# A change to a kernel

A Trainium2 kernel in raw Bass. Each change is traced through the code before it is run; then its result is given, and at the end why.

## The inputs

From the reference program:

~~~python
kernel_name = 'mk_lm_tower_d1_tok_ids256_r4_1c4cf9'
~~~

The reference program's inputs, by name, type and shape:

~~~text
x: int32 [8, 256]
L0_tok_byte_embed: float32 [64, 32]
L0_tok_channel_embed: float32 [4, 32]
L0_tok_start_token: float32 [32]
L0_tok_in_w: float32 [64, 32]
L0_tok_in_b: float32 [64]
L0_tok_conv_w: float32 [6, 64, 64, 3]
L0_tok_conv_b: float32 [6, 64]
L0_tok_pw_w: float32 [6, 64, 64]
L0_tok_pw_b: float32 [6, 64]
L0_tok_out1_w: float32 [64, 64]
L0_tok_out1_b: float32 [64]
L0_tok_out2_w: float32 [64, 64]
L0_tok_out2_b: float32 [64]
L0_attn_Q: float32 [8, 64, 64]
L0_attn_E: float32 [8, 64, 64]
L0_ffn_ln1_w: float32 [64]
L0_ffn_ln2_w: float32 [64]
L0_ffn_wq: float32 [64, 64]
L0_ffn_wk: float32 [32, 64]
L0_ffn_wv: float32 [32, 64]
L0_ffn_wo: float32 [64, 64]
L0_ffn_router_w: float32 [8, 64]
L0_ffn_w1: float32 [8, 170, 64]
L0_ffn_w2: float32 [8, 64, 170]
L0_ffn_w3: float32 [8, 170, 64]
~~~

## The kernel

This version passes the check below. Parts that the changes do not touch are left out, as marked.

~~~python
import concourse.bass as bass
from concourse import mybir
from contextlib import ExitStack
import numpy as np
B, T, C, V, EMB = 8, 256, 64, 64, 32
LAYERS, TAPS, PAD = 6, 3, 64
HEADS = 8
NH, NKV, HD = 4, 2, 16
NE, HID, MAIN = 8, 170, 128
REM = HID - MAIN
PAIRS, TILES, P = 4, 16, 128
RC = 3
# ... lines 13 to 18 left out
ATT_SCALE, FFN_SCALE, HH_SCALE = 64.0, 16.0, 4.0
def tower(nc, x, tcn_w, tcn_b, out2_b, emb, in_b, attn_q, attn_e, qkv_w, wo_t, ln1, ln2, router,
          w1m, w1r, w3m, w3r, w2m, w2r, cos_t, sin_t, out):
    f32, f16, bf16, i32 = mybir.dt.float32, mybir.dt.float16, mybir.dt.bfloat16, mybir.dt.int32
# ... lines 23 to 27 left out
    with ctx:
        def sb(name, shape, dt=f32):
            return ctx.enter_context(nc.sbuf_tensor(name, shape, dt))
        def sem(name):
            return ctx.enter_context(nc.semaphore(name))
        banks = ctx.enter_context(nc.psum_tensor("bank", [P, 8, 512], f32))
        bank = [banks[:, i, :] for i in range(8)]
# ... lines 35 to 56 left out
        identf = sb("identf", [P, P])
        ident16 = sb("ident16", [P, P], f16)
        identb = sb("identb", [P, P], bf16)
        trimul = sb("trimul", [P, 64])
# ... lines 61 to 65 left out
        h = sb("h", [P, TILES, V])
        cen = sb("cen", [P, 2, 4, V])
# ... lines 68 to 83 stand in the diff
        hh = shared[:, 0:RING * 512].rearrange("p (j c) -> p j c", j=RING)
        hhx = shared[:, RING * 512:RING * 512 + CH * 512].bitcast(f16) \
            .rearrange("p (j w c) -> p j w c", j=CH, w=2)
        qT = sb("qT", [P, 2, 4, 512])
        oT = sb("oT", [P, 2, 4, P])
        oTx = sb("oTx", [P, 2, 2, 4, P], f16)
        ewx = sb("ewx", [P, 2, 4, C], f16)
# ... lines 91 to 95 left out
        WOH = 2 * C + 2
# ... lines 97 to 102 left out
        rot = sb("rot", [P, 4, 96])
        qst = sb("qst", [P, 2, 4, 6, 6, HD], bf16)
# ... lines 105 to 131 left out
        x2 = idx[:, :, :].rearrange("p a b -> p (a b)").bitcast(f32).rearrange("p (g c) -> p g c", c=C)
# ... lines 133 to 142 left out
        names = ["ld_tok", "ld_emb", "ld_tcn0", "ld_tcn1", "ld_lns", "ld_attn", "ld_ffn", "ld_w1", "ld_w3", "ld_w2", "stored", "wlow_ready", "high_cast", "lns_ready",
                 "gchain", "consts", "memz", "bd_zero", "vchain", "embc_ready", "table_ps", "table_ready",
# ... lines 145 to 153 stand in the diff
                 "rexp_ready", "gate_ready", "a_ps", "b_ps", "sil_ready", "hh_ready", "w2_ps", "mix_ready",
# ... lines 155 to 161 stand in the diff
        GATE_STEPS = ((3, 4, 6), (14, 15, 16), (25, 26, 27), (30, 31, 34))
        ROUTE_BANK = ((1, 0), (1, 0), (2, 256), (2, 288))
        A_BANK, B_BANK, DOWN_BANK, SUM_BANK, LAST_BANK = (0, 4), (3, 5), (6, 1), 2, (0, 7)
# ... lines 165 to 226 left out
        def _(pool):
            n = [0]
            def link(ins):
                n[0] += 1
                ins.then_inc(S["gchain"], 1)
                pool.wait_ge(S["gchain"], n[0])
            made = [0]
            def const(ins):
                made[0] += 1
                ins.then_inc(S["consts"], 1)
                pool.wait_ge(S["consts"], made[0])
# ... lines 238 to 267 left out
            for half in range(2):
                q = slice(64 * half, 64 * half + 64)
                const(nc.gpsimd.affine_select(out=trimul[q, :], in_=trimul[q, :], compare_op=ALU.is_ge, fill=0.0, base=0,
# ... lines 271 to 279 stand in the diff
                const(nc.gpsimd.affine_select(out=m[:, :, :], in_=m[:, :, :], compare_op=ALU.is_ge, fill=NEG, base=0,
# ... lines 281 to 290 left out
            def split(dst, src, ready):
                link(nc.gpsimd.tensor_copy(dst[:, :, 0, :], src))
                nc.gpsimd.tensor_tensor(dst[:, :, 1, :], src, dst[:, :, 0, :], ALU.subtract).then_inc(S[ready], 1)
# ... lines 294 to 300 left out
            def first_split(p):
# ... lines 302 to 308 stand in the diff
                nc.gpsimd.tensor_tensor(h[:, g4, :], L[:, g4, :], stat[:, 1, g4].unsqueeze(2)
                                        .to_broadcast([P, 4, V]), ALU.subtract).then_inc(S["h_ready"], 1)
            def variance2_root(p):
                inverse_root(12, 11, p, "var2_ready", "rstd2_ready")
# ... lines 313 to 318 left out
            def square2_root(p):
                inverse_root(6, 5, p, "q1_ready", "rinv_ready")
            def second_split(p):
                pool.wait_ge(S["hr_ready"], p + 1)
                if p:
                    pool.wait_ge(S["trh_ps"], p)
                split(shlB[:, :, :, :], hrB[:, :, :], "hsplit_ready")
            def third_root(p):
                inverse_root(8, 7, p, "ss_ready", "r2_ready")
            def third_split(p):
# ... lines 329 to 335 stand in the diff
                link(nc.gpsimd.tensor_tensor(m[:, :, 0:2, :], m[:, :, 0:2, :], m[:, :, 2:4, :], ALU.add))
# ... lines 337 to 344 left out
            def low_part(u):
# ... lines 346 to 348 left out
                    pool.wait_ge(S["w2_ps"], 16 * (n_ - 1) + 4 * FREED[i] + 4)
# ... lines 350 to 370 stand in the diff
                qk = rq[:, :, 0:96]
# ... lines 372 to 405 left out
            def pair_copies(p):
                d_ = qst[:, p % 2, :, :, :, :]
                q_, k_ = slice(0, 4), slice(4, 6)
# ... lines 409 to 413 left out
            def low_rows(g):
                pool.wait_ge(S["o_high"], g + 1)
                nc.gpsimd.tensor_tensor(oTx[:, g % 2, 1, :, :], oT[:, g % 2, :, :], oTx[:, g % 2, 0, :, :],
                                        ALU.subtract).then_inc(S["o_low"], 1)
                pool.wait_ge(S["o_low"], g + 1)
            for g in range(TILES):
                p, s = g // 4, g % 4
                if g:
# ... lines 422 to 440 stand in the diff
            pair_parts(2)
            second_split(3)
# ... lines 443 to 472 left out
        def _(act):
# ... lines 474 to 533 left out
            def exponentials(p):
                act.wait_ge(S["lsub_ready"], p + 1)
                if p >= 2:
# ... lines 537 to 590 stand in the diff
                    act.wait_ge(S["e_ps"], g - 1)
                nc.scalar.copy(oTx[:, g % 2, 0, :, :], oT[:, g % 2, :, :]).then_inc(S["o_high"], 1)
            def h_rows(p):
                act.wait_ge(S["trh_ps"], p + 1)
                nc.scalar.copy(hTs[:, 4 * p:4 * p + 4, :].rearrange("p a b -> p (a b)"),
                               bank[QKV_BANK[p]][:, 0:256].bitcast(f16)).then_inc(S["hTs_ready"], 1)
            def stacked(g):
# ... lines 598 to 603 stand in the diff
            q_out(0, 2)
            q_out(0, 3)
            outer_out(0)
            exponentials(0)
# ... lines 608 to 636 stand in the diff
                act.wait_ge(S["p2_ps"], 3 * b + u + 1)
# ... lines 638 to 718 left out
        def _(dve):
            n = [0]
            def link(ins):
                n[0] += 1
                ins.then_inc(S["vchain"], 1)
                dve.wait_ge(S["vchain"], n[0])
# ... lines 725 to 800 left out
            def bc4(ap):
                return ap.unsqueeze(2).to_broadcast([P, 4, V])
# ... lines 803 to 824 left out
            def ln0_b(p):
                centre(p, L[:, 4 * p:4 * p + 4, :], cen[:, p % 2], sqr[:, p % 2], 3, "var_ready")
# ... lines 827 to 830 left out
            def ln0_c(p):
                g4 = slice(4 * p, 4 * p + 4)
# ... lines 833 to 859 stand in the diff
                if p:
                    dve.wait_ge(S["hr_ready"], p)
# ... lines 862 to 886 left out
            def ln2_c(p):
                g4 = slice(4 * p, 4 * p + 4)
                dve.wait_ge(S["rstd2_ready"], p + 1)
                link(V_.tensor_tensor(xf[:, g4, :], cenB[:, :, :], bc4(stat[:, 12, g4]), ALU.mult))
                link(V_.tensor_tensor(stat[:, 10, g4], stat[:, 12, g4], stat[:, 12, g4], ALU.mult))
                link(V_.tensor_tensor(stat[:, 10, g4], stat[:, 10, g4], stat[:, 9, g4], ALU.mult))
                V_.tensor_scalar(stat[:, 5, g4], stat[:, 10, g4], 1.0 / V, 1e-6, ALU.mult, ALU.add) \
                    .then_inc(S["q1_ready"], 1)
            def ln2_d(p):
                g4 = slice(4 * p, 4 * p + 4)
                dve.wait_ge(S["rinv_ready"], p + 1)
                if p:
                    dve.wait_ge(S["hsplit_ready"], p)
                V_.tensor_tensor(hrB[:, :, :], xf[:, g4, :], bc4(stat[:, 6, g4]), ALU.mult) \
                    .then_inc(S["hr_ready"], 1)
            def rotary(p):
                dve.wait_ge(S["qkv_ps"], p + 1)
                if p == 2:
                    dve.wait_ge(S["parts1_ready"], 6)
                src = bank[QKV_BANK[p]][:, :].rearrange("p (a c) -> p a c", a=4)
                qk = src[:, :, 0:96]
                for d in range(2):
                    def half(ap, k):
# ... lines 910 to 943 stand in the diff
# ... lines 944 to 946 left out
            dve.wait_ge(S["logits_read"], 1)
            ln0_b(0)
            ln0_a(0)
# ... lines 950 to 957 stand in the diff
            ln0_a(1)
            ln0_b(1)
# ... lines 960 to 972 stand in the diff
                if g == 6:
# ... lines 974 to 1003 stand in the diff
                d_ = nms[:, b % 2, :, 0:3 * NH].rearrange("p a (n k) -> p a n k", k=3)
# ... lines 1005 to 1016 left out
            def shares(b):
# ... lines 1018 to 1020 left out
                for half, b_ in enumerate((2, 7)):
                    heads = slice(2 * half, 2 * half + 2)
# ... lines 1023 to 1035 left out
            def rms_rows(p):
                g4 = slice(4 * p, 4 * p + 4)
# ... lines 1038 to 1044 stand in the diff
            def router_rows(p, b_):
                dve.wait_ge(S["trf_ps"], p + 1)
                V_.tensor_copy(fTs[:, 4 * p:4 * p + 4, :].rearrange("p a b -> p (a b)"),
                               bank[b_][:, 0:256].bitcast(f16)).then_inc(S["fTs_ready"], 1)
# ... lines 1049 to 1209 left out
        def _(pe):
            def mm(out_, l_, r_, a, z, skip=False):
                return nc.tensor.matmul(out_, l_, r_, start=a, stop=z, skip_group_check=skip)
# ... lines 1213 to 1289 left out
            def prep(p):
                pe.wait_ge(S["s_ready"], p + 1)
                pe.wait_ge(S["consts"], 3)
# ... lines 1293 to 1383 stand in the diff
                    r = nc.tensor.transpose(b_[:, 64 * a:64 * a + 64].bitcast(f16),
                                            shlB[:, a, :, :].rearrange("p a b -> p (a b)"), ident16[:, :])
                r.then_inc(S["trh_ps"], 1)
            def qkv(p):
                pe.wait_ge(S["hTs_ready"], p + 1)
# ... lines 1389 to 1395 left out
            def stack(g):
                p = g // 4
                if p >= 2:
                    pe.wait_ge(S["parts2_ready"], 6 * (p - 1))
                elif p == 1:
# ... lines 1401 to 1409 stand in the diff
                    pe.wait_ge(S["rq_ready"], 1)
                for n_ in range(6):
                    r = nc.tensor.transpose(bank[stack_bank(g)][0:96, 64 * n_:64 * n_ + 64].bitcast(bf16),
                                            qst[:, p % 2, g % 4, n_, :, :].rearrange("p a b -> p (a b)"),
                                            identb[:, :])
                r.then_inc(S["stk_ps"], 1)
            def scores_for_max(b, u):
# ... lines 1417 to 1429 stand in the diff
                        r = mm(o[:, P * n_:P * n_ + P], qkT[:, 2 * b, n_, :], qkT[:, 2 * b, NH + n_ // 2, :],
# ... lines 1431 to 1448 left out
            def scores_shifted(b, u):
# ... lines 1450 to 1456 stand in the diff
                    pe.wait_ge(S["exp2_ready"], U - 1)
                o = bank[5 + U % 2]
# ... lines 1459 to 1473 left out
            def values(b):
                pe.wait_ge(S["exp2_ready"], 3 * b + 3)
                if b < 6:
                    pe.wait_ge(S["v_ready"], b // 2 + 1)
# ... lines 1478 to 1484 stand in the diff
                for n_ in range(NH):
                    o = bank[7][32 * n_:32 * n_ + 32, 0:T]
                    c0 = T * (n_ % 2)
# ... lines 1488 to 1491 left out
            def out_rows(b):
                pe.wait_ge(S["yT_ready"], b + 1)
# ... lines 1494 to 1500 stand in the diff
                        r = mm(bank[b_][:, WOH * a:WOH * a + WOH], yT[rows_, b % 2, P * a:P * a + P],
                               wo_sb[rows_, c0:c0 + WOH], True, True)
                r.then_inc(S["wo_ps"], 1)
            def f_transposed(p, b_):
# ... lines 1505 to 1509 left out
                elif p == 2:
                    pe.wait_ge(S["ym_ready"], TILES)
                else:
                    pe.wait_ge(S["rexp_in"], 3)
# ... lines 1514 to 1520 stand in the diff
                c_ = ROUTE_BANK[p][1]
# ... lines 1522 to 1535 left out
            outer_sums(0)
            omega(0)
# ... lines 1538 to 1567 stand in the diff
            project(TILES - 1)
# ... lines 1569 to 1730 left out
def kernel(**inputs):
# ... lines 1732 to 1751 left out
    sin_t = (_np.tile(_np.sin(ang) * sign, (1, NH + NKV)) * scale).astype(_np.float32)
# ... lines 1753 to 1759 stand in the diff
# ... lines 1760 to 1775 left out
~~~

## The check

Each version is built for the chip and then run in the instruction-level simulator with its race detector on. The run must end, and the outputs must be finite and agree with the reference within bounds. A version can fail by a data race, a semaphore race, a deadlock, NaN or inf, wrong values, a read of memory that it has not written, or a refusal by the build. The simulator fills memory that was never written with NaN and refuses most reads of bytes that still belong to an earlier tile.

## Change 1, to the kernel above

~~~diff
--- before.py
+++ after.py
@@ -68,16 +68,15 @@
         sqr = sb("sqr", [P, 2, 4, V])
         ex = sb("ex", [P, 2, 4, V])
         stat = sb("stat", [P, 16, TILES])
-        s2 = sb("s2", [P, 2, 4, 2, V])
-        shl = sb("shl", [P, 2, 4, 4, V], f16)
+        s2 = sb("s2", [P, 2, 4, V])
+        shl = sb("shl", [P, 2, 4, 2, V], f16)
         qw = sb("qw", [P, 4, P])
         qwh = sb("qwh", [P, 2, 4, P], f16)
         ew = sb("ew", [P, 4, C])
         sTs = sb("sTs", [P, TILES, P], f16)
         shared = sb("shared", [P, 12288])
-        bdT = shared[:, 0:4096].rearrange("p (n u) -> p n u", u=P)
-        bdS = shared[:, 4096:8192].rearrange("p (n u) -> p n u", u=P)
-        bdM = shared[:, 8192:11264].rearrange("p (b k u) -> p b k u", k=3, u=P)
+        sTd = shared[:, 0:1024].rearrange("p (x t) -> p x t", x=2)
+        Ms = shared[:, 1024:1792].rearrange("p (x b k u) -> p x b k u", x=2, k=3, u=C)
         om = shared[:, 11264:12288].rearrange("p (a c) -> p a c", a=2)
         rq = shared[:, 8704:9216].rearrange("p (a c) -> p a c", c=P)
         RING = 6
@@ -145,9 +144,9 @@
                  "pads_ready", "ids_ready", "ids_ps", "selb_ready", "x0_ready", "onehot_ready", "emb_ps", "x_ready", "conv_ps", "hid_ready", "out_gelu", "pw_ps", "pw_gelu",
                  "out1_ps", "logits_ps", "logits_read", "lsub_ready", "exp_ready", "lsum_ready", "ln_ready",
                  "var_ready", "rstd_ready", "s_ready", "shl0_ready", "shl_ready", "h_ready", "tr32_ps", "tr16_ps",
-                 "sTs_ready", "twice_ready", "bdT_ready", "bdS_ready", "bdS0_ready", "twice0_ready", "M_ps", "M_ready", "q_ps", "q_ready", "om_ps",
+                 "sTs_ready", "turned_ready", "M_ps", "M_ready", "q_ps", "q_ready", "om_ps",
                  "om_ready", "o_ps", "o_ready", "o_high", "o_low", "e_ps", "h2_ready", "cen3_ready", "var2_ready", "rstd2_ready",
-                 "q1_ready", "rinv_ready", "hr_ready", "hsplit_ready", "rq_ready", "v2_ready", "parts1_ready", "copies1_ready", "trh_ps", "hTs_ready", "qkv_ps", "rope_ready",
+                 "q1_ready", "rinv_ready", "hr_ready", "hsplit_ready", "rq_ready", "v2_ready", "parts0_ready", "copies0_ready", "parts1_ready", "copies1_ready", "trh_ps", "hTs_ready", "qkv_ps", "rope_ready",
                  "parts2_ready", "v_ready", "split_ready", "stk_ps", "stk_ready", "p1_ps", "max_ready", "nms_ready",
                  "nmT_ps", "nmT_ready", "p2_ps", "exp2_ready", "y_ps", "yT_ready", "wo_ps", "x2_ready", "ym_ready",
                  "ss_ready", "r2_ready", "fs_ready", "fsplit_ready", "trf_ps", "fTs_ready", "rt_ps", "rexp_in",
@@ -155,7 +154,8 @@
                  "sum_ps", "added", "odd_mixed", "last_acc", "last_odd", "fin_ready", "wts_ready", "w1cast", "w2_scaled", "w2_cast", "hx_ready", "hi_ready", "lo_ready",
                  "wt_zero_low", "wt_zero_high"]
         S = {n: sem(n) for n in names}
-        QKV_BANK = (5, 5, 2, 1)
+        QKV_BANK = (3, 3, 7, 1)
+        QUERY_BANK = ((2, 3, 2, 3), (3, 0, 3, 0), (3, 0, 3, 0), (0, 0, 0, 1))
         STACK_B = {(1, 0): 6, (1, 1): 7, (2, 1): 8, (2, 2): 9, (3, 0): 10, (3, 1): 11, (4, 1): 12, (4, 2): 13,
                    (5, 0): 14, (5, 1): 15}
         RMS_SQUARE, RMS_ROWS = {4: 0, 5: 1, 7: 2}, {5: 0, 6: 1, 8: 2}
@@ -271,9 +271,6 @@
                                         pattern=[[1, 64]], channel_multiplier=-1))
             const(nc.gpsimd.memset(neghalf[:, :], -0.5))
             pool.wait_ge(S["onehot_ready"], PAIRS)
-            const(nc.gpsimd.memset(bdT[:, :, :], 0.0))
-            const(nc.gpsimd.memset(bdS[:, :, :], 0.0))
-            const(nc.gpsimd.memset(bdM[:, :, :, :], 0.0))
             for m in (mask_t, mask_s):
                 link(nc.gpsimd.memset(m[:, :, :], 0.0))
             for m, sgn in ((mask_t, -1), (mask_s, 1)):
@@ -302,7 +299,7 @@
                 pool.wait_ge(S["s_ready"], p + 1)
                 if p >= 2:
                     pool.wait_ge(S["M_ps"], p - 1)
-                split(shl[:, p % 2, :, 1:3, :], s2[:, p % 2, :, 0, :], "shl_ready")
+                split(shl[:, p % 2, :, :, :], s2[:, p % 2, :, :], "shl_ready")
             def first_h(p):
                 g4 = slice(4 * p, 4 * p + 4)
                 pool.wait_ge(S["ln_ready"], 1)
@@ -329,7 +326,7 @@
                 pool.wait_ge(S["fs_ready"], p + 1)
                 if p >= 2:
                     pool.wait_ge(S["trf_ps"], p - 1)
-                split(shl[:, p % 2, :, 1:3, :], s2[:, p % 2, :, 0, :], "fsplit_ready")
+                split(shl[:, p % 2, :, :, :], s2[:, p % 2, :, :], "fsplit_ready")
             def head_sum(b):
                 pool.wait_ge(S["ym_ready"], 2 * b + 2)
                 m = ym[:, b % 2, :, :, :]
@@ -350,21 +347,7 @@
                 nc.gpsimd.tensor_tensor(hhx[:, i, 1, :], hh[:, u % RING, :], hhx[:, i, 0, :],
                                         ALU.subtract).then_inc(S["lo_ready"], 1)
                 pool.wait_ge(S["lo_ready"], u + 1)
-            def first_twice():
-                pool.wait_ge(S["shl0_ready"], 1)
-                nc.gpsimd.tensor_copy(shl[:, 0, :, 0:4:3, :], shl[:, 0, :, 1:3, :]).then_inc(S["twice0_ready"], 1)
-                pool.wait_ge(S["twice0_ready"], 1)
-            def first_chunk_rows():
-                pool.wait_ge(S["s_ready"], 1)
-                for i, (src, dst) in enumerate(((0, 0), (1, 1), (0, 1), (1, 0))):
-                    sq = slice(64 * src, 64 * src + 64)
-                    dq = slice(64 * dst, 64 * dst + 64)
-                    o = bdS[dq, 0:8, dq].rearrange("p (a cc) i -> p a cc i", cc=2)[:, :, src, :]
-                    nc.gpsimd.tensor_copy(o, s2[sq, 0, :, dst, :]).then_inc(S["bdS0_ready"], 1)
-                    pool.wait_ge(S["bdS0_ready"], i + 1)
             variance_root(0)
-            first_twice()
-            first_chunk_rows()
             variance_root(1)
             def last_rotary():
                 pool.wait_ge(S["rq_ready"], 1)
@@ -422,19 +405,20 @@
                     low_rows(g - 1)
                 if s == 0 and p + 1 < PAIRS:
                     first_split(p + 1)
+                if s == 0 and p >= 2:
+                    second_split(p - 2)
                 if g == 4:
                     first_h(0)
                 if s == 1 and p:
                     first_h(p)
-                    if p:
-                        variance2_root(p - 1)
                 if s == 2 and p:
-                    square2_root(p - 1)
+                    variance2_root(p - 1)
                 if s == 3:
                     if p:
-                        second_split(p - 1)
+                        square2_root(p - 1)
                     if p + 2 < PAIRS:
                         variance_root(p + 2)
+            second_split(2)
             low_rows(TILES - 1)
             pair_parts(1)
             last_roots()
@@ -537,54 +521,31 @@
                     act.wait_ge(S["lsum_ready"], p - 1)
                 nc.scalar.activation(ex[:, p % 2, :, :], L[:, 4 * p:4 * p + 4, :], ACT.Exp) \
                     .then_inc(S["exp_ready"], 1)
-            def chunk_rows(p):
-                act.wait_ge(S["s_ready"], p + 1)
-                act.wait_ge(S["consts"], 9)
-                for src in range(2):
-                    for dst in range(2):
-                        sq = slice(64 * src, 64 * src + 64)
-                        dq = slice(64 * dst, 64 * dst + 64)
-                        o = bdS[dq, 8 * p:8 * p + 8, dq].rearrange("p (a cc) i -> p a cc i", cc=2)[:, :, src, :]
-                        r = nc.scalar.copy(o, s2[sq, p % 2, :, dst, :])
-                r.then_inc(S["bdS_ready"], 1)
-            def rows_twice(p):
-                act.wait_ge(S["shl_ready"], p)
-                nc.scalar.copy(shl[:, p % 2, :, 0:4:3, :], shl[:, p % 2, :, 1:3, :]) \
-                    .then_inc(S["twice_ready"], 1)
             def turned_rows(p):
                 act.wait_ge(S["tr32_ps"], p + 1)
-                for hf in range(2):
-                    q = slice(64 * hf, 64 * hf + 64)
-                    r = nc.scalar.copy(bdT[q, 8 * p:8 * p + 8, q], bank[0][q, :].rearrange("p (a u) -> p a u", u=64))
-                    if p == 0 and hf == 0:
-                        sixteen_turned(p)
-                r.then_inc(S["bdT_ready"], 1)
-                if p:
-                    sixteen_turned(p)
+                nc.scalar.copy(sTd[:, p % 2, :], bank[0][:, :]).then_inc(S["turned_ready"], 1)
             def sixteen_turned(p):
                 act.wait_ge(S["tr16_ps"], p + 1)
                 nc.scalar.copy(sTs[:, 4 * p:4 * p + 4, :].rearrange("p a b -> p (a b)"),
                                bank[1][:, 0:256].bitcast(f16)).then_inc(S["sTs_ready"], 1)
             def outer_out(p):
                 act.wait_ge(S["M_ps"], p + 1)
-                for hf in range(2):
-                    q = slice(64 * hf, 64 * hf + 64)
-                    r = nc.scalar.copy(bdM[q, 2 * p:2 * p + 2, :, q],
-                                       bank[1][q, 0:384].rearrange("p (b k j) -> p b k j", b=2, k=3))
-                r.then_inc(S["M_ready"], 1)
+                nc.scalar.copy(Ms[:, p % 2, :, :, :].rearrange("p b k j -> p (b k j)"), bank[1][:, 0:384]) \
+                    .then_inc(S["M_ready"], 1)
             def q_out(p, a):
                 act.wait_ge(S["q_ps"], 4 * p + a + 1)
                 if p == 0 and a == 0:
                     act.wait_ge(S["wlow_ready"], 2)
                 if p >= 2:
                     act.wait_ge(S["o_ps"], 4 * (p - 1))
-                nc.scalar.mul(qT[:, p % 2, a, :], bank[2 + a % 2][:, :], 1.0 / ATT_SCALE).then_inc(S["q_ready"], 1)
+                nc.scalar.mul(qT[:, p % 2, a, :], bank[QUERY_BANK[p][a]][:, :], 1.0 / ATT_SCALE) \
+                    .then_inc(S["q_ready"], 1)
             def o_out(g):
                 act.wait_ge(S["o_ps"], g + 1)
                 if g >= 2:
                     act.wait_ge(S["o_low"], g - 1)
                 nc.scalar.mul(oT[:, g % 2, :, :].rearrange("p a (cc t) -> p cc a t", cc=2),
-                              bank[6][:, :].rearrange("p (cc a t) -> p cc a t", cc=2, a=4), 1.0 / ATT_SCALE) \
+                              banks[:, 6:8, 0:256].rearrange("p cc (a t) -> p cc a t", a=4), 1.0 / ATT_SCALE) \
                     .then_inc(S["o_ready"], 1)
                 act.wait_ge(S["o_ready"], g + 1)
                 if g >= 2:
@@ -598,6 +559,14 @@
                 act.wait_ge(S["stk_ps"], g + 1)
                 nc.scalar.copy(qkT[:, g, :, :].rearrange("p a b -> p (a b)"),
                                bank[stack_bank(g)][0:96, 0:384].bitcast(bf16)).then_inc(S["stk_ready"], 1)
+            def first_copies():
+                d_ = qst[:, 0, :, :, :, :]
+                q_, k_ = slice(0, 4), slice(4, 6)
+                for heads, dst, src, parts in ((q_, 1, 0, 1), (q_, 2, 0, 1), (k_, 3, 0, 1), (k_, 5, 0, 1), (q_, 4, 3, 2),
+                                               (k_, 4, 1, 3)):
+                    act.wait_ge(S["parts0_ready"], parts)
+                    nc.scalar.copy(d_[:, :, heads, dst, :], d_[:, :, heads, src, :]).then_inc(S["copies0_ready"], 1)
+            sixteen_turned(0)
             turned_rows(0)
             q_out(0, 0)
             q_out(0, 1)
@@ -608,29 +577,30 @@
             exponentials(1)
             for g in range(TILES):
                 p, s = g // 4, g % 4
-                if s == 3 and p + 1 < PAIRS:
+                if s == 2 and p + 1 < PAIRS:
+                    q_out(p + 1, 0)
+                o_out(g)
+                if s == 1 and p + 1 < PAIRS:
+                    sixteen_turned(p + 1)
+                    turned_rows(p + 1)
+                if s == 1 and p >= 2:
+                    h_rows(p - 2)
+                if g == 13:
+                    first_copies()
+                if s == 2 and p + 1 < PAIRS:
+                    q_out(p + 1, 1)
+                    outer_out(p + 1)
+                    q_out(p + 1, 2)
                     q_out(p + 1, 3)
-                o_out(g)
                 if g == 2:
                     exponentials(2)
                     exponentials(3)
                 if g == 3:
                     act.wait_ge(S["lsum_ready"], PAIRS)
                     nc.scalar.activation(stat[:, 1, :], stat[:, 0, :], ACT.Ln).then_inc(S["ln_ready"], 1)
-                if s == 0 and p + 1 < PAIRS:
-                    chunk_rows(p + 1)
-                if s == 0 and p >= 2:
-                    h_rows(p - 2)
-                if s == 1 and p + 1 < PAIRS:
-                    rows_twice(p + 1)
-                    turned_rows(p + 1)
-                if s == 2 and p + 1 < PAIRS:
-                    q_out(p + 1, 0)
-                    q_out(p + 1, 1)
-                    outer_out(p + 1)
-                    q_out(p + 1, 2)
-                if p == PAIRS - 1:
-                    stacked(s)
+                if g >= TILES - 2:
+                    stacked(2 * (g - TILES + 2))
+                    stacked(2 * (g - TILES + 2) + 1)
                 if g == 11:
                     nc.scalar.activation(warm[:, :], vcol[:, :], ACT.Exp)
             def probs(b, u):
@@ -833,27 +803,22 @@
                 dve.wait_ge(S["rstd_ready"], p + 1)
                 if p >= 2:
                     dve.wait_ge(S["shl_ready"], max(p - 2, 1))
-                    dve.wait_ge(S["M_ps"], p - 1)
-                    if p == 2:
-                        dve.wait_ge(S["bdS0_ready"], 4)
-                    else:
-                        dve.wait_ge(S["bdS_ready"], p - 2)
-                V_.tensor_tensor(s2[:, p % 2, :, :, :], cen[:, p % 2, :, :].unsqueeze(2).to_broadcast([P, 4, 2, V]),
-                                 stat[:, 4, g4].unsqueeze(2).unsqueeze(2).to_broadcast([P, 4, 2, V]), ALU.mult) \
+                    dve.wait_ge(S["o_ps"], 4 * (p - 1))
+                V_.tensor_tensor(s2[:, p % 2, :, :], cen[:, p % 2, :, :], bc4(stat[:, 4, g4]), ALU.mult) \
                     .then_inc(S["s_ready"], 1)
             def mask_omega(g):
                 dve.wait_ge(S["om_ps"], g + 1)
                 if g >= 2:
                     dve.wait_ge(S["o_ps"], g - 1)
-                V_.tensor_tensor(om[:, g % 2, :].rearrange("p (a t) -> p a t", t=64),
-                                 bank[4][:, :].rearrange("p (a t) -> p a t", t=64),
-                                 trimul[:, :].unsqueeze(1).to_broadcast([P, 8, 64]), ALU.mult) \
+                V_.tensor_tensor(om[:, g % 2, :].rearrange("p (x j t) -> p x j t", x=2, t=64),
+                                 banks[:, 4:6, 0:256].rearrange("p x (j t) -> p x j t", t=64),
+                                 trimul[:, :].unsqueeze(1).unsqueeze(1).to_broadcast([P, 2, 4, 64]), ALU.mult) \
                     .then_inc(S["om_ready"], 1)
             def ln2_a(p):
                 g4 = slice(4 * p, 4 * p + 4)
                 dve.wait_ge(S["e_ps"], 4 * p + 4)
                 dve.wait_ge(S["h_ready"], p + 1)
-                V_.tensor_tensor(h[:, g4, :], h[:, g4, :], bank[7][:, 0:256].rearrange("p (a c) -> p a c", a=4),
+                V_.tensor_tensor(h[:, g4, :], h[:, g4, :], bank[2][:, 0:256].rearrange("p (a c) -> p a c", a=4),
                                  ALU.add).then_inc(S["h2_ready"], 1)
                 dve.wait_ge(S["h2_ready"], p + 1)
             def ln2_b(p):
@@ -910,34 +875,27 @@
                         return ap.rearrange("p a (n two e) -> p a n two e", two=2, e=8)[:, :, :, k, :]
                     link(V_.tensor_tensor(half(rot[:, :, :], d), half(qk, 1 - d), half(sin4[:, :, :], d), ALU.mult))
                 link(V_.tensor_tensor(qk, qk, cos4[:, :, :], ALU.mult))
-                dve.wait_ge(S["consts"], 13)
+                dve.wait_ge(S["consts"], 10)
                 V_.tensor_scalar(vaug[:, 4 * p:4 * p + 4, :, 0:HD],
                                  src[:, :, 96:128].rearrange("p a (n e) -> p a n e", e=HD), 1.0 / FFN_SCALE, None,
                                  ALU.mult)
                 V_.tensor_tensor(rope[:, :, :], qk, rot[:, :, :], ALU.add).then_inc(S["v_ready"], 1)
                 dve.wait_ge(S["v_ready"], p + 1)
-            def exact_parts(p):
-                if p >= 2:
-                    dve.wait_ge(S["stk_ps"], 4 * (p - 1))
+            def exact_parts():
                 r6 = rope[:, :, :].rearrange("p a (n e) -> p a n e", e=HD)
                 t6 = rot[:, :, :].rearrange("p a (n e) -> p a n e", e=HD)
-                d_ = qst[:, p % 2, :, :, :, :]
-                link(V_.tensor_copy(d_[:, :, :, 0, :], r6))
+                d_ = qst[:, 0, :, :, :, :]
+                V_.tensor_copy(d_[:, :, :, 0, :], r6).then_inc(S["parts0_ready"], 1)
+                dve.wait_ge(S["parts0_ready"], 1)
                 link(V_.tensor_tensor(t6, r6, d_[:, :, :, 0, :], ALU.subtract))
-                link(V_.tensor_copy(d_[:, :, 0:4, 3, :], t6[:, :, 0:4, :]))
-                link(V_.tensor_copy(d_[:, :, 4:6, 1, :], t6[:, :, 4:6, :]))
-            def exact_parts_end(p):
-                t6 = rot[:, :, :].rearrange("p a (n e) -> p a n e", e=HD)
-                d_ = qst[:, p % 2, :, :, :, :]
-                V_.tensor_tensor(d_[:, :, 0:4, 5, :], t6[:, :, 0:4, :], d_[:, :, 0:4, 3, :], ALU.subtract)
-                V_.tensor_tensor(d_[:, :, 4:6, 2, :], t6[:, :, 4:6, :], d_[:, :, 4:6, 1, :], ALU.subtract)
-                V_.tensor_copy(d_[:, :, 0:4, 1, :], d_[:, :, 0:4, 0, :])
-                V_.tensor_copy(d_[:, :, 0:4, 2, :], d_[:, :, 0:4, 0, :])
-                V_.tensor_copy(d_[:, :, 0:4, 4, :], d_[:, :, 0:4, 3, :])
-                V_.tensor_copy(d_[:, :, 4:6, 3, :], d_[:, :, 4:6, 0, :])
-                V_.tensor_copy(d_[:, :, 4:6, 5, :], d_[:, :, 4:6, 0, :])
-                V_.tensor_copy(d_[:, :, 4:6, 4, :], d_[:, :, 4:6, 1, :]).then_inc(S["split_ready"], 1)
-                dve.wait_ge(S["split_ready"], min(p, 2) + 1)
+                V_.tensor_copy(d_[:, :, 0:4, 3, :], t6[:, :, 0:4, :]).then_inc(S["parts0_ready"], 1)
+                V_.tensor_copy(d_[:, :, 4:6, 1, :], t6[:, :, 4:6, :]).then_inc(S["parts0_ready"], 1)
+                dve.wait_ge(S["parts0_ready"], 3)
+                V_.tensor_tensor(d_[:, :, 0:4, 5, :], t6[:, :, 0:4, :], d_[:, :, 0:4, 3, :], ALU.subtract) \
+                    .then_inc(S["split_ready"], 1)
+                V_.tensor_tensor(d_[:, :, 4:6, 2, :], t6[:, :, 4:6, :], d_[:, :, 4:6, 1, :], ALU.subtract) \
+                    .then_inc(S["split_ready"], 1)
+                dve.wait_ge(S["split_ready"], 2)
             dve.wait_ge(S["ld_tcn1"], 80)
             last_residual(0)
             last_residual(1)
@@ -950,8 +908,8 @@
             logits_out(1)
             ln0_c(0)
             dve.wait_ge(S["s_ready"], 1)
-            link(V_.tensor_copy(shl[:, 0, :, 1, :], s2[:, 0, :, 0, :]))
-            V_.tensor_tensor(shl[:, 0, :, 2, :], s2[:, 0, :, 0, :], shl[:, 0, :, 1, :], ALU.subtract) \
+            link(V_.tensor_copy(shl[:, 0, :, 0, :], s2[:, 0, :, :]))
+            V_.tensor_tensor(shl[:, 0, :, 1, :], s2[:, 0, :, :], shl[:, 0, :, 0, :], ALU.subtract) \
                 .then_inc(S["shl0_ready"], 1)
             logits_out(2)
             logits_out(3)
@@ -960,13 +918,14 @@
             dve.wait_ge(S["consts"], 6)
             for g in range(TILES):
                 p, s = g // 4, g % 4
-                if g not in (11, 15):
-                    mask_omega(g)
+                mask_omega(g)
                 if g == 1:
                     ln0_a(2)
                     exp_sum(0)
                     exp_sum(1)
                     ln0_a(3)
+                if g == 2:
+                    ln0_b(2)
                 if g == 3:
                     exp_sum(2)
                     exp_sum(3)
@@ -974,30 +933,26 @@
                     link(V_.memset(nms[:, :, :, :], 0.0))
                 if s == 0 and p + 1 < PAIRS:
                     ln0_c(p + 1)
+                if g == 12:
+                    exact_parts()
+                if s == 0 and p >= 2 or g == 5:
+                    ln2_a(p - 1)
                 if s == 1 and p:
-                    ln2_a(p - 1)
                     ln2_b(p - 1)
-                if s == 2:
-                    if p:
-                        ln2_c(p - 1)
-                    if p >= 2:
-                        mask_omega(g + 1)
-                        ln2_d(p - 1)
-                        rotary(p - 2)
-                if s == 3:
-                    if p == 1:
-                        ln2_d(0)
-                    if p + 2 < PAIRS:
-                        ln0_b(p + 2)
-                    if p == 2:
-                        exact_parts(0)
-                        exact_parts_end(0)
+                if s == 2 and p:
+                    ln2_c(p - 1)
+                if s == 3 and p:
+                    ln2_d(p - 1)
+                if s == 3 and p >= 2:
+                    rotary(p - 2)
+                if g == 7:
+                    ln0_b(3)
             def row_max(b):
                 for u in range(3):
                     dve.wait_ge(S["p1_ps"], 3 * b + u + 1)
                     g, h0, nh = (2 * b, 0, 4) if u == 0 else (2 * b + 1, 2 * (u - 1), 2)
                     V_.tensor_reduce(nmx[:, g, h0:h0 + nh],
-                                     bank[3 + (3 * b + u) % 2][:, :].rearrange("p (n s) -> p n s", n=nh),
+                                     bank[4 - (3 * b + u) % 2][:, :].rearrange("p (n s) -> p n s", n=nh),
                                      AX, ALU.max, negate=True).then_inc(S["max_ready"], 1)
                 dve.wait_ge(S["max_ready"], 3 * b + 3)
                 src, r_ = nmx[:, 2 * b:2 * b + 2, :], nmr[:, b % 2, :, :]
@@ -1038,7 +993,7 @@
                 dve.wait_ge(S["r2_ready"], p + 1)
                 if p >= 2:
                     dve.wait_ge(S["fsplit_ready"], p - 1)
-                V_.tensor_tensor(s2[:, p % 2, :, 0, :], x2[:, g4, :], bc4(stat[:, 8, g4]), ALU.mult) \
+                V_.tensor_tensor(s2[:, p % 2, :, :], x2[:, g4, :], bc4(stat[:, 8, g4]), ALU.mult) \
                     .then_inc(S["fs_ready"], 1)
             def b8(ap):
                 return ap.unsqueeze(2).to_broadcast([P, 4, NE])
@@ -1293,91 +1248,109 @@
                 if p == 0:
                     pe.wait_ge(S["out_gelu"], 2)
                 else:
-                    pe.wait_ge(S["bdT_ready"], p)
+                    pe.wait_ge(S["turned_ready"], p)
+                    pe.wait_ge(S["q_ready"], 4 * p)
                     pe.wait_ge(S["M_ready"], p)
                 for a in range(4):
-                    r = nc.tensor.transpose(bank[0][:, P * a:P * a + P],
-                                            s2[:, p % 2, a, :, :].rearrange("p a b -> p (a b)"), identf[:, :])
+                    r = mm(bank[0][:, P * a:P * a + P], s2[:, p % 2, a, :].unsqueeze(1).to_broadcast([P, 2, V]),
+                           identf[:, :], True, True)
                 r.then_inc(S["tr32_ps"], 1)
                 pe.wait_ge(S["shl_ready" if p else "shl0_ready"], max(p, 1))
                 for a in range(4):
                     r = nc.tensor.transpose(bank[1][:, 64 * a:64 * a + 64].bitcast(f16),
-                                            shl[:, p % 2, a, 1:3, :].rearrange("p a b -> p (a b)"), ident16[:, :])
+                                            shl[:, p % 2, a, :, :].rearrange("p a b -> p (a b)"), ident16[:, :])
                 r.then_inc(S["tr16_ps"], 1)
             def outer_sums(p):
                 pe.wait_ge(S["sTs_ready"], p + 1)
-                if p == 0:
-                    pe.wait_ge(S["twice0_ready"], 1)
-                else:
-                    pe.wait_ge(S["twice_ready"], p)
                 for hf in range(2):
                     for k in range(3):
                         o = bank[1][:, 64 * (3 * hf + k):64 * (3 * hf + k) + 64]
                         parts = [(2 * hf, 64 if k == 0 else P)] + ([(2 * hf + 1, 64)] if k == 2 else [])
                         prods = [(a, rows, x_, w_) for a, rows in parts for x_, w_ in ((0, 0), (0, 1), (1, 0))]
                         for i, (a, rows, x_, w_) in enumerate(prods):
-                            r = mm(o, shl[0:rows, p % 2, a, 2 * x_:2 * x_ + 2, :].rearrange("p a b -> p (a b)"),
-                                   shl[0:rows, p % 2, a, 1 + w_, :], i == 0, i == len(prods) - 1)
+                            r = mm(o, shl[0:rows, p % 2, a, x_, :].unsqueeze(1).to_broadcast([rows, 2, V]),
+                                   shl[0:rows, p % 2, a, w_, :], i == 0, i == len(prods) - 1)
                 r.then_inc(S["M_ps"], 1)
             def query(p, a):
                 pe.wait_ge(S["sTs_ready"], p + 1)
                 if p == 0 and a == 0:
                     pe.wait_ge(S["wts_ready"], 1)
                     pe.wait_ge(S["out_gelu"], PAIRS)
-                if 4 * p + a >= 2:
-                    pe.wait_ge(S["q_ready"], 4 * p + a - 1)
+                if p == 0 and a >= 2:
+                    pe.wait_ge(S["q_ready"], a - 1)
+                if p in (1, 2):
+                    if a == 1:
+                        pe.wait_ge(S["turned_ready"], p + 1)
+                    else:
+                        pe.wait_ge(S["q_ready"], 4 * p + max(a - 1, 0))
+                if p == 3:
+                    if a == 0:
+                        pe.wait_ge(S["turned_ready"], 4)
+                    elif a == 3:
+                        pe.wait_ge(S["M_ready"], 4)
+                    else:
+                        pe.wait_ge(S["q_ready"], 4 * p + a)
                 rhs = sTs[:, 4 * p:4 * p + 4, :].rearrange("p a b -> p (a b)")
                 for w in range(2):
-                    r = mm(bank[2 + a % 2][:, :], qwh[:, w, a, :], rhs, w == 0, w == 1)
+                    r = mm(bank[QUERY_BANK[p][a]][:, :], qwh[:, w, a, :], rhs, w == 0, w == 1)
                 r.then_inc(S["q_ps"], 1)
             def omega(g):
                 p = g // 4
                 pe.wait_ge(S["q_ready"], 4 * p + 4)
-                pe.wait_ge(S["bdT_ready"], p + 1)
+                pe.wait_ge(S["turned_ready"], p + 1)
                 if g == 0:
-                    pe.wait_ge(S["logits_read"], 1)
+                    pe.wait_ge(S["logits_read"], 2)
                 if g >= 1:
                     pe.wait_ge(S["om_ready"], g)
-                for cc in range(2):
+                for x, rows_ in enumerate((lo_, hi_)):
+                    for cc, cols_ in enumerate((lo_, hi_)):
+                        t0 = P * (g % 4) + 64 * cc
+                        r = mm(bank[4 + x][cols_, 0:256].rearrange("p (j t) -> p j t", j=4),
+                               sTd[rows_, p % 2, t0:t0 + 64], qT[rows_, p % 2, :, t0:t0 + 64], True, True, True)
+                r.then_inc(S["om_ps"], 1)
+            def carried(g, phase):
+                p = g // 4
+                if phase == 0:
+                    pe.wait_ge(S["M_ready"], p + 1)
+                    if g == 0:
+                        pe.wait_ge(S["logits_read"], 4)
+                    else:
+                        pe.wait_ge(S["o_ready"], g)
+                for x, rows_ in enumerate((lo_, hi_)):
+                    cc = (1 - x, x)[phase]
+                    k = 2 * (g % 2) + cc
+                    if k == 0:
+                        continue
+                    first = phase == 0
                     t0 = P * (g % 4) + 64 * cc
-                    r = mm(bank[4][:, 256 * cc:256 * cc + 256].rearrange("p (a t) -> p a t", a=4),
-                           bdT[:, 2 * g + cc, :], qT[:, p % 2, :, t0:t0 + 64], True, True)
-                r.then_inc(S["om_ps"], 1)
+                    q_ = qT[rows_, p % 2, :, t0:t0 + 64].rearrange("p (a h) t -> p a h t", h=2)
+                    for h2, cols_ in enumerate((lo_, hi_)):
+                        o = bank[6 + cc][cols_, P * x:P * x + P].rearrange("p (a t) -> p a t", a=2)
+                        mm(o, Ms[rows_, p % 2, (g // 2) % 2, k - 1, :], q_[:, :, h2, :], first, False, True)
             def attend(g):
                 p = g // 4
                 pe.wait_ge(S["om_ready"], g + 1)
-                if p == 0:
-                    pe.wait_ge(S["bdS0_ready"], 4)
-                else:
-                    pe.wait_ge(S["bdS_ready"], p)
-                pe.wait_ge(S["M_ready"], p + 1)
-                if g == 0:
-                    pe.wait_ge(S["logits_read"], 3)
-                if g >= 1:
-                    pe.wait_ge(S["o_ready"], g)
-                for cc in range(2):
-                    k = 2 * (g % 2) + cc
-                    o = bank[6][:, 256 * cc:256 * cc + 256]
-                    t0 = P * (g % 4) + 64 * cc
-                    r = mm(o, bdS[:, 2 * g + cc, :], om[:, g % 2, 256 * cc:256 * cc + 256], True, k == 0)
-                    if k:
-                        r = mm(o.rearrange("p (a t) -> p a t", a=4), bdM[:, g // 2, k - 1, :],
-                               qT[:, p % 2, :, t0:t0 + 64], False, True)
+                pe.wait_ge(S["s_ready"], p + 1)
+                for cc, rows_ in enumerate((lo_, hi_)):
+                    o_ = om[rows_, g % 2, :].rearrange("p (a h t) -> p a h t", h=2, t=64)
+                    for h2, cols_ in enumerate((lo_, hi_)):
+                        r = mm(bank[6 + cc][cols_, 0:256].rearrange("p (a t) -> p a t", a=4), s2[rows_, p % 2, g % 4, :],
+                               o_[:, :, h2, :], 2 * (g % 2) + cc == 0, True, True)
                 r.then_inc(S["o_ps"], 1)
             def project(g):
                 pe.wait_ge(S["o_low"], g + 1)
                 if g == 0:
-                    pe.wait_ge(S["logits_read"], 4)
+                    pe.wait_ge(S["q_ready"], 3)
                 if g % 4 == 0 and g:
                     pe.wait_ge(S["h2_ready"], g // 4)
                 for a in range(4):
                     for n, (x_, w_) in enumerate(((0, 0), (0, 1), (1, 0))):
-                        r = mm(bank[7][:, 64 * (g % 4):64 * (g % 4) + 64], oTx[:, g % 2, x_, a, :], ewx[:, w_, a, :],
+                        r = mm(bank[2][:, 64 * (g % 4):64 * (g % 4) + 64], oTx[:, g % 2, x_, a, :], ewx[:, w_, a, :],
                                a == 0 and n == 0, a == 3 and n == 2)
                 r.then_inc(S["e_ps"], 1)
             def rows(p):
                 pe.wait_ge(S["hsplit_ready"], p + 1)
-                before = (("logits_read", 2), ("v_ready", 1), ("q_ready", TILES), ("stk_ready", 8))[p]
+                before = (("q_ready", 3 * PAIRS), ("v_ready", 1), ("o_ready", TILES), ("stk_ready", 8))[p]
                 pe.wait_ge(S[before[0]], before[1])
                 b_ = bank[QKV_BANK[p]]
                 for a in range(4):
@@ -1401,9 +1374,10 @@
                     pe.wait_ge(S["parts1_ready"], 6)
                     pe.wait_ge(S["copies1_ready"], 6)
                 else:
-                    pe.wait_ge(S["split_ready"], 1)
+                    pe.wait_ge(S["split_ready"], 2)
+                    pe.wait_ge(S["copies0_ready"], 6)
                 if g < 2:
-                    pe.wait_ge(S[("bdT_ready", "M_ready")[g]], PAIRS)
+                    pe.wait_ge(S["q_ready"], TILES)
                 else:
                     pe.wait_ge(S["stk_ready"], g - 1 if g < 4 else g)
                 if g == 8:
@@ -1417,13 +1391,13 @@
                 pe.wait_ge(S["stk_ready"], 2 * b + (1 if u == 0 else 2))
                 U = 3 * b + u
                 if U == 0:
-                    pe.wait_ge(S["consts"], 14)
-                    pe.wait_ge(S["q_ready"], TILES)
+                    pe.wait_ge(S["consts"], 11)
+                    pe.wait_ge(S["om_ready"], TILES)
                 if U == 1:
-                    pe.wait_ge(S["om_ready"], TILES)
+                    pe.wait_ge(S["v_ready"], 2)
                 if U >= 2:
                     pe.wait_ge(S["max_ready"], U - 1)
-                o = bank[3 + U % 2]
+                o = bank[4 - U % 2]
                 if u == 0:
                     mm(o[:, :], identb[:, :], mask_t[:, :, :].rearrange("p a b -> p (a b)"), True, False)
                     for n_ in range(NH):
@@ -1450,7 +1424,7 @@
                 pe.wait_ge(S["nmT_ready"], b + 1)
                 U = 3 * b + u
                 if U == 0:
-                    pe.wait_ge(S["v_ready"], 2)
+                    pe.wait_ge(S["om_ready"], TILES)
                 if U == 1:
                     pe.wait_ge(S["o_ready"], TILES)
                 if U >= 2:
@@ -1478,7 +1452,7 @@
                 else:
                     pe.wait_ge(S["v2_ready"], 1)
                 if b == 0:
-                    pe.wait_ge(S["h2_ready"], PAIRS)
+                    pe.wait_ge(S["v_ready"], 3)
                 else:
                     pe.wait_ge(S["yT_ready"], b)
                     pe.wait_ge(S["ym_ready"], 2 * b)
@@ -1494,7 +1468,7 @@
                 if b:
                     pe.wait_ge(S["ym_ready"], 2 * b)
                 else:
-                    pe.wait_ge(S["v_ready"], 3)
+                    pe.wait_ge(S["h2_ready"], PAIRS)
                     pe.wait_ge(S["ld_ffn"], 12 * 16)
                 for a in range(2):
                     for rows_, c0, b_ in ((lo_, 0, 2), (hi_, WOH, 7)):
@@ -1514,7 +1488,7 @@
                     pe.wait_ge(S["fin_ready"], 2)
                 for a in range(4):
                     r = nc.tensor.transpose(bank[b_][:, 64 * a:64 * a + 64].bitcast(f16),
-                                            shl[:, p % 2, a, 1:3, :].rearrange("p a b -> p (a b)"), ident16[:, :])
+                                            shl[:, p % 2, a, :, :].rearrange("p a b -> p (a b)"), ident16[:, :])
                 r.then_inc(S["trf_ps"], 1)
             def routed(p, b_):
                 pe.wait_ge(S["fTs_ready"], p + 1)
@@ -1538,30 +1512,30 @@
             pe.wait_ge(S["ld_attn"], 48)
             for g in range(TILES):
                 p, s = g // 4, g % 4
-                if s == 0 and p >= 2:
-                    rows(p - 2)
-                if s == 3 and p + 1 < PAIRS:
-                    query(p + 1, 3)
-                    attend(g)
-                    omega(g + 1)
-                else:
-                    if g + 1 < TILES:
-                        omega(g + 1)
-                    attend(g)
                 if s == 2 and p + 1 < PAIRS:
                     query(p + 1, 0)
-                    outer_sums(p + 1)
+                carried(g, 0)
+                if g + 1 < TILES:
+                    omega(g + 1)
+                carried(g, 1)
+                attend(g)
+                if s == 1 and p + 1 < PAIRS:
+                    prep(p + 1)
+                if s == 1 and p >= 2:
+                    rows(p - 2)
+                if s == 2 and p + 1 < PAIRS:
+                    query(p + 1, 1)
                 if g:
                     project(g - 1)
-                if s == 1 and p + 1 < PAIRS:
-                    prep(p + 1)
                 if s == 2 and p + 1 < PAIRS:
-                    query(p + 1, 1)
+                    outer_sums(p + 1)
                     query(p + 1, 2)
-                if s == 1 and p >= 2:
+                    query(p + 1, 3)
+                if g in (11, 14):
                     qkv(p - 2)
-                if p == PAIRS - 1:
-                    stack(s)
+                if g >= TILES - 2:
+                    stack(2 * (g - TILES + 2))
+                    stack(2 * (g - TILES + 2) + 1)
             scores_for_max(0, 0)
             scores_for_max(0, 1)
             scores_for_max(0, 2)
@@ -1753,7 +1727,7 @@
     arrs = {
         "x": a["x"], "tcn_w": tcn_w, "tcn_b": tcn_b, "out2_b": t["tok_out2_b"][None, :], "emb": emb,
         "in_b": t["tok_in_b"][None, :],
-        "attn_q": t["attn_Q"].transpose(1, 0, 2).reshape(C, HEADS * C),
+        "attn_q": t["attn_Q"].reshape(2, 4, C, C).transpose(2, 1, 0, 3).reshape(C, HEADS * C),
         "attn_e": t["attn_E"].transpose(0, 2, 1),
         "qkv_w": cat(t["ffn_wq"].T, t["ffn_wk"].T, t["ffn_wv"].T),
         "wo_t": t["ffn_wo"].T, "ln1": t["ffn_ln1_w"][:, None], "ln2": t["ffn_ln2_w"][:, None],
~~~

### Trace

1. Inventory, in diff order.
- s2 and shl lose their duplicate copies. bdT/bdS/bdM become sTd (shared 0:1024) and Ms (1024:1792).
- - Semaphores: twice*, bdT* and bdS* go; turned_ready, parts0_ready, copies0_ready come. QKV_BANK becomes (3,3,7,1); QUERY_BANK is new.
- Pool: three memsets go (consts drops by 3), first_twice and first_chunk_rows go, second_split and the roots move.
- ACT: one-copy turned_rows and outer_out, o_out over banks 6:8, first_copies, new loop order.
- DVE: s2 waits, mask_omega over banks 4:6, ln2_a from bank 2, exact_parts split, loop order, row_max bank 4-U%2.
- PE: matmul by identf in prep, broadcast weights, half-array omega, carried, attend; project to bank 2; moved waits; loop order. Host: attn_q permuted.

2. Head layout. The host reshape(2,4,C,C).transpose(2,1,0,3) gives columns (j, x, c), so qT rows half x, index j is head 4x+j. omega writes `bank[4 + x][cols_, 0:256]` as (j t), and om is (x j t), so head 4x+j again. attend reads om as (a h t), head 2a+h, and puts h2 in the partition half and a in columns. carried splits j into (a h) and writes columns P*x+64a, that is a_global = 2x+a. Heads agree, and o_out yields the (h, c) by a layout project used before.

3. Does accumulation survive four writers per bank? At g=1, cc=0 gives k=2 and cc=1 gives k=3. Phase 0: x=0 writes bank 7 columns 0:128 with start, x=1 writes bank 6 columns 128:256 with start. Phase 1: x=0 writes bank 6 columns 0:128 and x=1 bank 7 columns 128:256, without start. The Trainium skill's PSUM page states that a starting matmul clears the bits of the whole bank on the quadrants written, so the phase 1 columns are clear and are overwritten, not added to old data. attend then adds on 0:256. At g=0, bank 6 has k=0: both carried writes are skipped and attend starts with `2 * (g % 2) + cc == 0`. Each h2 half is two quadrants of its own. The sums are right.

4. Can two row tiles collide in one bank? omega puts x=0 in bank 4, x=1 in bank 5. attend's low rows follow carried's low rows in bank 6, and high follow high in bank 7. Between phases, bank 6 changes from high rows to low rows; omega(g+1) lies between, except at g=15, where `if g + 1 < TILES` is false and x=1 to bank 6 is directly followed by x=0 to bank 6. The PSUM page forbids different row tiles on one bank at the same time. The tensor page says matmuls start and end in program order, but also that tiles overlap. This stays open as a chip hazard; whether the race detector reports two writes of one engine is not shown.

5. sTd and Ms contents. s2 as a [P,2,V] broadcast times identf gives the transposed rows on both halves. Ms gets both halves from the broadcast weights, and its matrix is symmetric (hi·hi, hi·lo, lo·hi). turned_rows copies all 512 columns, outer_out all 384. Every byte read is written, so the memsets are not needed. Reuse: turned_rows(2) at g=5 follows o_out(5), o_ps 6, after all pair-0 reads; outer_out(2) at g=6 likewise.

6. Did the removed memset order earlier users of shared? Pool still has `pool.wait_ge(S["onehot_ready"], PAIRS)` before variance_root(0), whose rstd_ready leads to s_ready 1, tr32_ps 1, then sTd. That chain stands.

7. consts: the removed three sit after the sixth, so waits 3 and 6 stay; 13 becomes 10 and 14 becomes 11.

8. Query banks. p=0: 2,3,2,3, a=2 waits q_ready 1, a=3 waits 2. p=1: a=0 bank 3 waits 4; a=1 bank 0 waits turned_ready 2; a=2 waits 5; a=3 waits 6, the read of a=1. p=3: a=0 waits turned_ready 4; a=1 and a=2 wait 13 and 14; a=3 in bank 1 waits M_ready 4. prep(p) waits q_ready 4p before bank 0. project(0) waits q_ready 3, bank 2's last reader. All closed.

9. The s2 reuse: ln0_c(2) waits `o_ps` 4, ln0_c(3) waits 8; attend reads s2 last, and prep came earlier on PE. Pool's reading of slot 1 is covered by shl_ready 1.

10. Loop at g=7 and 8. DVE g=7: mask_omega(7), ln2_d(0), needing Pool square2_root(0) at g=7, which needs ln2_c(0) of g=6; then ln0_b(3) feeds Pool variance_root(3). DVE g=8: ln0_c(3), then ln2_a(1) waits e_ps 8, project(7) at PE g=8, which needs low_rows(7), the first act of Pool g=8. No cycle. Pool second_split(0) needs hr_ready 1 from g=7; PE rows(0) at g=9 needs hsplit_ready 1 and q_ready 12, both earlier. ACT h_rows(0) at g=9 follows, then qkv(0) at g=11 and rotary(0).

11. Loop at g=12 to 15. project(12) at g=13 waits h2_ready 3, from ln2_a(2) at DVE g=12, needing project(11) at PE g=12. rows(1) needs hsplit_ready 2 (Pool g=12) and v_ready 1. first_copies at ACT g=13 needs parts0_ready 3 from DVE g=12. stack(0) at g=14 needs split_ready 2, copies0_ready 6 and q_ready 16. stack(2) waits stk_ready 1, given at ACT g=14. rotary(1) at g=15 needs qkv_ps 2 from PE g=14. It closes.

12. exact_parts against its old copies: q 1,2 from 0 and 4 from 3; k 3,5 from 0 and 4 from 1. The list matches, each with its parts count.

13. After the loop: banks 4 and 3 for scores wait om_ready 16 and v_ready 2; banks 5 and 6 wait om_ready 16 and o_ready 16. rows(2) in bank 7 waits o_ready 16; values(0) in bank 7 waits v_ready 3. The positions of rows(2), qkv(2) and rotary(2) are left out, so whether they precede values(0) cannot be read here. out_rows(0) waits h2_ready 4 for bank 2. The definition line of lo_ and hi_ is left out too.

14. Weighing: values, counts and the loop close on printed lines. The riskiest new access is carried's unstarted write beside a started one; phase 0's `first` closes its value. What remains possible is the row-tile adjacency at g=15 and the unseen tail order around values(0). The forecast is a pass.

Verdict before the run: it passes the check (chance of passing: 71 in 100).

### Result

The version was refused by the build.

~~~text
AssertionError: matmul: the stationary operand (lhsT) lowers to [[512, 128], [0, 2], [1, 64]], which must be a [K, M] pattern with exactly one free dimension (got 3 dims including the partition dim); slice or rearrange lhsT so its free dims merge (the compiler back end: "RHS AP can only have one free dimension")
  line 1164, in tower: @block.tensor
  line 1503, in _: prep(0)
  line 1255, in prep: r = mm(bank[0][:, P * a:P * a + P], s2[:, p % 2, a, :].unsqueeze(1).to_broadcast([P, 2, V]),
  line 1167, in mm: return nc.tensor.matmul(out_, l_, r_, start=a, stop=z, skip_group_check=skip)
~~~

## Trying a fix

The message refuses the stationary operand of the first `mm` in `prep(0)`: `[[512, 128], [0, 2], [1, 64]]`. 128 is the partition count, 512 the row of `s2` (2 * 4 * 64), and `[0, 2]` comes from `.unsqueeze(1).to_broadcast([P, 2, V])`. A step of 0 cannot merge with `[1, 64]`, so two free dimensions remain where one is allowed. The change removed the stored duplicate and put this broadcast in its place. `outer_sums` has the same slip: its `shl` operand is broadcast to `[rows, 2, V]`. A repair can supply both output halves from a 64-column operand. Two matmuls, into partitions 0:64 and 64:128, do so and keep the smaller `s2` and `shl`; storing duplicates again would undo that. In `outer_sums` each half completes its own accumulation before the other begins.

~~~diff
--- before.py
+++ after.py
@@ -1253,5 +1253,6 @@
                     pe.wait_ge(S["M_ready"], p)
                 for a in range(4):
-                    r = mm(bank[0][:, P * a:P * a + P], s2[:, p % 2, a, :].unsqueeze(1).to_broadcast([P, 2, V]),
+                    for q0 in (0, 64):
+                        r = mm(bank[0][q0:q0 + 64, P * a:P * a + P], s2[:, p % 2, a, :],
                            identf[:, :], True, True)
                 r.then_inc(S["tr32_ps"], 1)
@@ -1268,6 +1269,7 @@
                         parts = [(2 * hf, 64 if k == 0 else P)] + ([(2 * hf + 1, 64)] if k == 2 else [])
                         prods = [(a, rows, x_, w_) for a, rows in parts for x_, w_ in ((0, 0), (0, 1), (1, 0))]
-                        for i, (a, rows, x_, w_) in enumerate(prods):
-                            r = mm(o, shl[0:rows, p % 2, a, x_, :].unsqueeze(1).to_broadcast([rows, 2, V]),
+                        for q0 in (0, 64):
+                            for i, (a, rows, x_, w_) in enumerate(prods):
+                                r = mm(o[q0:q0 + 64, :], shl[0:rows, p % 2, a, x_, :],
                                    shl[0:rows, p % 2, a, w_, :], i == 0, i == len(prods) - 1)
                 r.then_inc(S["M_ps"], 1)
~~~

Both stationary operands now have one contiguous free dimension of 64, and the two halves together write every row that `turned_rows` and `outer_out` read. Each `start` clears bits only on its own two quadrants, and the semaphore stays on the last matmul, so no count changes. The new risk is the 64-column output at partition 64, a form that `omega` also uses. A second fault in the schedule, never yet run, weighs more. Chance of passing: 72 in 100.

The patched version failed with a data race.

~~~text
PsumBankConflict: PSUM bank conflict (core 0): PE WRITE(bank) and the earlier PE WRITE(bank) both use PSUM bank 7, partitions 0-31, and nothing orders them: the earlier instruction is PE instruction #307 and engine PE is only synchronized with PE instructions through #306. PSUM collision: two Tensor Engine matmuls from different row tiles (stationary operands at SBUF partitions 0 and 64, tiling mode 64x64) write the same PSUM bank quadrant (partitions 0-63 and 0-63) without ordering. The PE array runs different row tiles of one tiling mode concurrently; on trn2 this is NRT error 1004 (PSUM_COLLISION) at 4 or more fp32 columns per matmul and silently wrong sums at 1-2 columns. Order the two with a semaphore wait, or put them on different banks. (neuron-cc's scheduler fences such pairs, in a pass concourse does not run; Tile serializes the accesses to each PSUM bank.)
[cut]
~~~

### A second try, on top of the first

The first fault is gone: the build accepts the operands, and a race that it hid now shows. Two matmuls with stationary operands at partitions 0 and 64 write bank 7 unordered; PE is synchronized only through #306. In `carried(0, 0)`, x=0 writes bank 7 from the low rows; in `carried(0, 1)`, x=1 writes it from the high rows. `omega(1)` between them waits only `om_ready` 1, which orders `omega(0)`, not the phase 0 write, likely #307. Step 4 saw this hazard but took the intervening omega as separation. At odd g bank 6 has it too. A repair can make phase 1 wait for phase 0's completion at every g. `om_ps` would serve except at g=15, which has no next omega; a semaphore on phase 0's last matmul always serves.

~~~diff
--- before.py
+++ after.py
@@ -153,5 +153,5 @@
                  "rexp_ready", "gate_ready", "a_ps", "b_ps", "sil_ready", "hh_ready", "w2_ps", "mix_ready",
                  "sum_ps", "added", "odd_mixed", "last_acc", "last_odd", "fin_ready", "wts_ready", "w1cast", "w2_scaled", "w2_cast", "hx_ready", "hi_ready", "lo_ready",
-                 "wt_zero_low", "wt_zero_high"]
+                 "wt_zero_low", "wt_zero_high", "carried_ps"]
         S = {n: sem(n) for n in names}
         QKV_BANK = (3, 3, 7, 1)
@@ -1319,4 +1319,6 @@
                     else:
                         pe.wait_ge(S["o_ready"], g)
+                if phase == 1:
+                    pe.wait_ge(S["carried_ps"], g + 1)
                 for x, rows_ in enumerate((lo_, hi_)):
                     cc = (1 - x, x)[phase]
@@ -1329,5 +1331,7 @@
                     for h2, cols_ in enumerate((lo_, hi_)):
                         o = bank[6 + cc][cols_, P * x:P * x + P].rearrange("p (a t) -> p a t", a=2)
-                        mm(o, Ms[rows_, p % 2, (g // 2) % 2, k - 1, :], q_[:, :, h2, :], first, False, True)
+                        r = mm(o, Ms[rows_, p % 2, (g // 2) % 2, k - 1, :], q_[:, :, h2, :], first, False, True)
+                if phase == 0:
+                    r.then_inc(S["carried_ps"], 1)
             def attend(g):
                 p = g // 4
~~~

Phase 0 always issues x=0 with k of 1 or 3, so `carried_ps` rises once per g and the wait for g+1 is always met. `attend` then keeps phase 1's row tile in each bank, and the next phase 0 waits `o_ready`. The change removed five semaphores and added three, so one more should fit. What remains is a fault in the later schedule or the unseen tail, since the run stopped early. Chance of passing: 77 in 100.

The patched version passed the check.

The passing run bears out both patches together. The first patch alone got past the build and then failed by the race; the second was run only on top of it, and the patched version was not run on a chip. The added wait cures the fault: it gives up overlap between the two `carried` phases, and the first loop of `prep` and all of `outer_sums` issue two matmuls where the change had one; the float16 transposes of `prep` are not doubled. In the second try "waits only `om_ready` 1" is false: `omega(1)` also waits `q_ready` 4 and `turned_ready` 1; none covers `carried(0, 0)`.

## Why change 1 failed

Two rules decide the case. By the build's message, a stationary operand must be a [K, M] pattern with one free dimension. Before the change the second copy was stored in memory, so `rearrange("p a b -> p (a b)")` flattened it into a single run of 128.

By the Trainium skill's PSUM page, two row tiles of the array may not write one bank at the same time, and software has to order them; the simulator checks this too. Another matmul issued between the two is no such order for the simulator's check: a wait or an explicit drain must cover the earlier one's completion. Before the change `attend` multiplied `bdS[:, 2 * g + cc, :]` and `bdM[:, g // 2, k - 1, :]` over all 128 partitions, so both writers of a bank 6 region used the same rows of the array. Splitting the heads over `lo_` and `hi_` rows removed that protection.

On a chip. The build refuses this version, so no program exists and nothing reaches a chip.

The trace in hindsight. Step 5 went wrong: "s2 as a [P,2,V] broadcast times identf gives the transposed rows on both halves." It followed the values and assumed that the operand was legal as weights; the "broadcast weights" of `outer_sums` were accepted the same way. The removed lines hinted at this: they kept a second physical copy.

Step 4 saw the second hazard but placed it too narrowly. It named bank 6 and the missing `omega` at g=15. Bank 7 changes from low rows to high at every g, from g=0 on, while bank 6 changes only at odd g, since at even g its `k` is 0 and both writes are skipped. Step 4 also left open whether the race detector reports two writes of one engine; the first try's run shows that it does. Step 14 carried both errors into its weighing: it limited the row-tile risk to g=15, left out the legality of the broadcast operands, and forecast a pass.

To carry over. When a change replaces a materialised duplicate with `to_broadcast` in a matmul's stationary operand, write out its [step, count] pairs: the free dimensions must merge into one, and a zero step of count 2 before a unit step does not. When it splits matmuls over row halves, look for a completion wait wherever a bank passes from one half to the other.
